# A change to a kernel

A Trainium2 kernel in Tile for eight cores. Each change is traced through the code before it is run; then its result is given, and at the end why.

## The inputs

From the reference program:

~~~python
kernel_name = 'mk_adj_resnorm_d4_adj_512_b93380'
~~~

The reference program's inputs, by name, type and shape, before any split over the cores:

~~~text
x: bfloat16 [2708, 512]
adj: bfloat16 [2708, 2708]
L0_gnn_W: bfloat16 [512, 512]
L0_gnn_b: bfloat16 [512]
L1_gnn_W_Q: bfloat16 [512, 512]
L1_gnn_W_K: bfloat16 [512, 512]
L1_gnn_W_V: bfloat16 [512, 512]
L2_gnn_Wq: bfloat16 [512, 512]
L2_gnn_bq: bfloat16 [512]
L2_gnn_Wk: bfloat16 [512, 512]
L2_gnn_bk: bfloat16 [512]
L2_gnn_Wv: bfloat16 [512, 512]
L2_gnn_bv: bfloat16 [512]
L3_gnn_W: bfloat16 [512, 512]
L3_gnn_b: bfloat16 [512]
~~~

## The kernel

This version passes the check below.

~~~python
import math
from concourse import mybir
import concourse.bass as bass
from concourse.libnrt import PhysicalAddress
from concourse.masks import make_identity
from concourse.replica_groups import get_dma_mask_from_physical, logical_to_physical_core_id
F32 = mybir.dt.float32
BF = mybir.dt.bfloat16
HF = mybir.dt.float16
ALU = mybir.AluOpType
ACTF = mybir.ActivationFunctionType
AX = mybir.AxisListType
N = 2708
D = 512
R = 8
L = 339
W = (128, 128, 83)
O = (0, 128, 256)
T = 3
W2 = W[2]
W2L = N - (R - 1) * L - O[2]
REM = N - 2 * R * 128
KU = (R, R, -(-REM // 128))
KT = sum(KU)
KBASE = (0, R, 2 * R)
KL = REM - (KU[2] - 1) * 128
PAD = KT * 128 - N
CB = (0, R * 128, 2 * R * 128)
CW = (R * 128, R * 128, REM)
SL = D // R
ISQ = 1.0 / math.sqrt(D)
GROUPS = [list(range(8))]
MESH = ("core_a", "core_b", "hbm")
def input_shard_spec():
    return {
        "L0_gnn_W": (MESH, None),
        "L1_gnn_W_K": (MESH, None),
        "L2_gnn_Wk": (None, MESH),
        "L2_gnn_Wv": (MESH, None),
    }
def kernel(tc, ins, outs):
    nc = tc.nc
    adj, x, out = ins["adj"], ins["x"], outs[0]
    pid = nc.sync.partition_id()
    with (
        tc.sbuf_pool(name="cst", bufs=1) as cst,
        tc.sbuf_pool(name="big", bufs=1) as big,
        tc.sbuf_pool(name="wk", bufs=3) as wk,
        tc.tile_pool(name="dram", bufs=1, space=bass.MemoryType.DRAM) as dram,
        tc.psum_pool(name="tp", bufs=2) as tpp,
        tc.psum_pool(name="acc", bufs=2) as accp,
        tc.psum_pool(name="sps", bufs=4) as sp,
        tc.manual_schedule(),
    ):
        nc.scalar.preload_act_table_set("natural_log_exp_and_others")
        def load_w(key, name, tag, eng=nc.sync):
            pool, bufs = (big, 3) if tag == "PT" else (cst, 1)
            w = pool.tile([128, 4, D], BF, name=name, tag=tag, bufs=bufs)
            eng.dma_start(out=w[:], in_=ins[key].rearrange("(c p) d -> p c d", p=128))
            return w
        def load_s(eng, key, name):
            w = cst.tile([SL, D], BF, name=name)
            eng.dma_start(out=w[:], in_=ins[key][:, :])
            return w
        X = [big.tile([128, KU[u], D], BF, name=f"X{u}", tag=f"V{u}") for u in range(T)]
        xr = x[0:R * L - L, :].rearrange("(r l) d -> l r d", l=L)
        wks = load_s(nc.scalar, "L1_gnn_W_K", "wks")
        wq = cst.tile([128, 4, D], BF, name="wq", tag="r0")
        def load_wq(h, eng):
            d = slice(h * 256, h * 256 + 256)
            eng.dma_start(out=wq[:, :, d], in_=ins["L1_gnn_W_Q"].rearrange("(c p) d -> p c d", p=128)[:, :, d])
        load_wq(0, nc.scalar)
        A = big.tile([128, T, N], BF, name="A")
        row0 = pid * L
        HALF = 4 * L
        for n0, n1 in ((0, HALF), (HALF, N)):
            nc.sync.dma_start(out=A[:, 0, n0:n1], in_=adj[bass.ds(row0, 128), n0:n1])
        nc.sync.dma_start(out=A[:, 1, :], in_=adj[bass.ds(row0 + O[1], 128), :])
        row4 = nc.s_assert_within(row0 + (O[2] + W2L) - 4 * (pid // 7), 0, N - (W2 - W2L),
                                  skip_runtime_bounds_check_because="core 7 is moved back by 4 rows")
        def load_a2():
            nc.sync.dma_start(out=A[0:W2L, 2, :], in_=adj[bass.ds(row0 + O[2], W2L), :])
            nc.sync.dma_start(out=A[W2L:W2, 2, :], in_=adj[bass.ds(row4, W2 - W2L), :])
        def load_x(u, r0, r1, eng=nc.sync):
            n = min(r1, 7)
            eng.dma_start(out=X[u][:, r0:n, :], in_=xr[O[u]:O[u] + 128, r0:n, :])
            if r1 == R:
                b = 7 * L + O[u]
                eng.dma_start(out=X[u][:, 7, :], in_=x[b:b + 128, :])
        load_x(0, 0, 2)
        nc.vector.memset(X[2][:, KU[2] - 1, :], 0.0)
        xl = big.tile([128, T, D], BF, name="xl")
        bb = cst.tile([128, 3, D], BF, name="bb")
        def behind(ap):
            gate = dram.tile([1, 1], F32, name="gate")
            nc.sync.dma_start(out=gate[:], in_=ap)
        def load_x2():
            for r in range(R):
                src, n, dst = r * L + O[2], (W2L if r == R - 1 else W2), r * W2
                while n:
                    k, p = divmod(dst, 128)
                    m = min(n, 128 - p)
                    nc.sync.dma_start(out=X[2][p:p + m, k, :], in_=x[src:src + m, :])
                    src, dst, n = src + m, dst + m, n - m
        def load_rest():
            nc.sync.dma_start(out=xl[:, 0:2, :], in_=x[bass.ds(row0, 256), :].rearrange("(t p) d -> p t d", p=128))
            nc.sync.dma_start(out=xl[0:W2L, 2, :], in_=x[bass.ds(row0 + O[2], W2L), :])
            nc.sync.dma_start(out=xl[W2L:W2, 2, :], in_=x[bass.ds(row4, W2 - W2L), :])
            for i, key in enumerate(("L0_gnn_b", "L2_gnn_bv", "L3_gnn_b")):
                nc.sync.dma_start(out=bb[:, i, :], in_=ins[key].rearrange("(o d) -> o d", o=1).to_broadcast([128, D]))
        idb = cst.tile([128, 128], BF, name="idb")
        make_identity(nc, idb[:])
        idh = cst.tile([128, 128], HF, name="idh")
        nc.gpsimd.tensor_copy(idh[:], idb[:])
        idf = cst.tile([128, 128], F32, name="idf")
        nc.gpsimd.tensor_copy(idf[:], idb[:])
        ones = cst.tile([1, 128], BF, name="ones")
        nc.vector.memset(ones[:], 1.0)
        onesf = cst.tile([128, 1], F32, name="onesf")
        nc.vector.memset(onesf[:], 1.0)
        onesg = cst.tile([1, 128], F32, name="onesg")
        nc.vector.memset(onesg[:], 1.0)
        eps = cst.tile([128, 2], F32, name="eps")
        nc.vector.memset(eps[:, 0:1], 1e-5)
        nc.vector.memset(eps[:, 1:2], 1e-8)
        w0t = cst.tile([128, 4, SL], BF, name="w0t")
        pack1 = cst.tile([128, 2 * SL + 1], F32, name="pack1")
        pack = cst.tile([128, 8, SL], BF, name="pack")
        dg = cst.tile([128, T, 3], F32, name="dg")
        dgs = cst.tile([128, 1], F32, name="dgs")
        nc.vector.memset(dg[:], 1.0)
        def spread(dst, src, pattern):
            with tc.collective(replica_groups=GROUPS, shared_outs=[dst], sems=1) as cc:
                inc = cc.remote_dma_broadcast_einops(dst, src, remote_sem=cc.sems[0], repeat=pattern)
                cc.wait_inc(cc.sems[0], inc, acquire=[dst])
        dve, act = nc.vector.tensor_copy, nc.scalar.copy
        Ar = big.tile([128, T, REM + PAD], BF, name="Ar")
        nc.vector.memset(Ar[:, :, REM:REM + PAD], 0.0)
        AT = big.tile([128, KT, L], BF, name="AT")
        SPLIT = (2108, N, 1000)
        def degree(t):
            w = W[t]
            junk = wk.tile([128, N + PAD], BF, name="junk", tag="Pt", bufs=2)
            n, n0 = SPLIT[t], HALF if t == 0 else 0
            for i, (a, b) in enumerate(((n0, n), (0, n0))[::-1] if n0 else ((0, n),)):
                nc.vector.tensor_scalar(out=junk[0:w, a:b], in0=A[0:w, t, a:b], scalar1=1.0, scalar2=0.0, op0=ALU.mult,
                                        op1=ALU.add, accum_out=dg[0:w, t, 2 * i:2 * i + 1])
            if n < N:
                nc.scalar.activation(junk[0:w, n:N], A[0:w, t, n:N], ACTF.Copy, accum_out=dg[0:w, t, 1:2])
        def inv_sqrt_degree(t):
            if t == 0:
                nc.vector.tensor_reduce(out=dgs[:], in_=dg[:, 0, :], op=ALU.add, axis=AX.X)
            elif SPLIT[t] < N:
                nc.vector.tensor_tensor(out=dg[:, t, 0:1], in0=dg[:, t, 0:1], in1=dg[:, t, 1:2], op=ALU.add)
            nc.scalar.activation(lnd[:, t:t + 1], dg[:, t, 0:1] if t else dgs[:], ACTF.Ln, bias=eps[:, 1:2])
            nc.scalar.activation(dis[:, t:t + 1], lnd[:, t:t + 1], ACTF.Exp, scale=-0.5)
        def pack_rest(t):
            w = W[t]
            nc.gpsimd.tensor_copy(Ar[0:w, t, 0:7 * W2].rearrange("p (r f) -> p r f", r=7),
                                  A[0:w, t, 0:7 * L].rearrange("p (r l) -> p r l", r=7)[:, :, O[2]:L])
            nc.gpsimd.tensor_copy(Ar[0:w, t, 7 * W2:REM], A[0:w, t, 7 * L + O[2]:N])
        def transpose_a(t, u, cp, pool=tpp):
            w = W[t]
            ps = pool.tile([128, R, 128], BF, name="tpA", tag={tpp: "tp", sp: "s", accp: "acc"}[pool])
            for j in range(KU[u]):
                src = A[0:w, t, j * L + O[u]:j * L + O[u] + 128] if u < 2 else Ar[0:w, t, j * 128:j * 128 + 128]
                nc.tensor.transpose(ps[:, j, 0:w], src, idb[0:w, 0:w])
            cp(AT[:, KBASE[u]:KBASE[u] + KU[u], O[t]:O[t] + w], ps[:, 0:KU[u], 0:w])
        def transpose_s(src, dst):
            ps = accp.tile([128, 4, SL], BF, name="tpS", tag="acc")
            for c in range(4):
                nc.tensor.transpose(ps[:, c, :], src[:, c * 128:(c + 1) * 128], idb[0:SL, 0:SL])
            nc.scalar.copy(dst, ps[:])
        wqt = big.tile([128, 4, D], BF, name="wqt", tag="PT", bufs=3)
        qs = cst.tile([128, 4], F32, name="qs")
        def transpose_q(c):
            ps = accp.tile([128, D], BF, name="tpW", tag="acc")
            for r in range(4):
                nc.tensor.transpose(ps[:, r * 128:(r + 1) * 128], wq[:, r, c * 128:(c + 1) * 128], idb[:])
            nc.scalar.activation(wqt[:, c, :], ps[:], ACTF.Copy, accum_out=qs[:, c:c + 1])
        dis = cst.tile([128, T], F32, name="dis")
        lnd = cst.tile([128, T], F32, name="lnd")
        disg = [cst.tile([128, R, 1], F32, name=f"disg{u}") for u in range(2)]
        disd = dram.tile([R, W2], F32, name="disd")
        disr = cst.tile([128, KU[2]], F32, name="disr")
        w0g = cst.tile([128, R, 4, SL], BF, name="w0g", tag="G2")
        wkt = cst.tile([128, 4, SL], BF, name="wkt")
        qb = wk.tile([128, 4, 128], BF, name="qb", tag="vl")
        g = {}
        def g1_mean():
            nc.gpsimd.tensor_scalar(out=qs[:], in0=qs[:], scalar1=-1.0 / D, scalar2=None, op0=ALU.mult)
            for c in range(4):
                nc.gpsimd.tensor_scalar(out=qb[:, c, :], in0=idb[:], scalar1=0.0, scalar2=qs[:, c:c + 1],
                                        op0=ALU.mult, op1=ALU.add)
        def g1_product():
            g["p"] = accp.tile([128, 4, SL], F32, name="gps", tag="acc")
            for m in range(4):
                for c in range(4):
                    nc.tensor.matmul(g["p"][:, m, :], lhsT=wqt[:, c, m * 128:(m + 1) * 128], rhs=wkt[:, c, :],
                                     start=(c == 0), stop=False)
                for c in range(4):
                    nc.tensor.matmul(g["p"][:, m, :], lhsT=qb[:, c, :], rhs=wkt[:, c, :], start=False, stop=(c == 3))
        def scale_x(k0, k1):
            for k in range(k0, k1):
                u = 0 if k < R else 1 if k < 2 * R else 2
                j, m = k - KBASE[u], KL if k == KT - 1 else 128
                s = disg[u][0:m, j, :] if u < 2 else disr[0:m, j:j + 1]
                nc.vector.tensor_scalar(out=X[u][0:m, j, :], in0=X[u][0:m, j, :], scalar1=s, scalar2=None,
                                        op0=ALU.mult)
        def xk(k, c):
            u = 0 if k < R else 1 if k < 2 * R else 2
            return X[u][:, k - KBASE[u], c * 128:(c + 1) * 128]
        with tc.collective(replica_groups=GROUPS, shared_outs=[disg[0][:], disg[1][:], disd[:]], sems=3) as cc:
            def send_dis(t):
                if t < 2:
                    return cc.remote_dma_broadcast_einops(disg[t][:], dis[:, t:t + 1], remote_sem=cc.sems[t],
                                                          repeat="R p f -> S p R f")
                return cc.remote_dma_broadcast_einops(disd[:], dis[0:W2, 2:3], remote_sem=cc.sems[2],
                                                      repeat="R p f -> S R (p f)")
            transpose_s(wks, wkt[:])
            transpose_q(0)
            transpose_q(1)
            degree(0)
            inv_sqrt_degree(0)
            pack_rest(0)
            inc0 = send_dis(0)
            cc.wait_inc(cc.sems[0], inc0, acquire=[disg[0][:]])
            behind(dis[0:1, 0:1])
            load_x(0, 2, 4)
            load_x(0, 4, 8)
            load_a2()
            w0s = load_s(nc.sync, "L0_gnn_W", "w0s")
            load_wq(1, nc.sync)
            transpose_a(0, 0, dve)
            transpose_a(0, 1, act)
            transpose_a(0, 2, act, sp)
            degree(1)
            inv_sqrt_degree(1)
            pack_rest(1)
            inc1 = send_dis(1)
            cc.wait_inc(cc.sems[1], inc1, acquire=[disg[1][:]])
            behind(dis[0:1, 1:2])
            load_x(1, 0, 4)
            load_x(1, 4, 8)
            load_x2()
            transpose_a(1, 0, dve, sp)
            transpose_a(1, 1, act)
            transpose_a(1, 2, act)
            scale_x(0, 8)
            degree(2)
            inv_sqrt_degree(2)
            pack_rest(2)
            inc2 = send_dis(2)
            cc.wait_inc(cc.sems[2], inc2, acquire=[disd[:]])
        dflat = disd[:, :].rearrange("r p -> (r p)")
        def load_dis():
            nc.sync.dma_start(out=disr[:, 0:KU[2] - 1],
                                in_=dflat[0:(KU[2] - 1) * 128].rearrange("(k p) -> p k", p=128))
            nc.sync.dma_start(out=disr[0:KL, KU[2] - 1:KU[2]],
                                in_=dflat[(KU[2] - 1) * 128:REM].rearrange("(p k) -> p k", k=1))
        gm = cst.tile([128, 2], F32, name="gm")
        gx = cst.tile([1, 1], F32, name="gx")
        pack1g = cst.tile([128, R, 2 * SL + 1], F32, name="pack1g")
        def g1_absmax():
            nc.vector.tensor_reduce(out=gm[:, 0:1], in_=g["p"][:], op=ALU.max, axis=AX.XY, apply_absolute_value=True)
        def g1_max():
            g["m"] = accp.tile([128, 128], F32, name="mps", tag="acc")
            nc.tensor.matmul(g["m"][0:1, :], lhsT=gm[:, 0:1], rhs=idf[:], start=True, stop=True)
            nc.vector.tensor_reduce(out=gx[:], in_=g["m"][0:1, :], op=ALU.max, axis=AX.X)
            nc.vector.tensor_scalar(out=gx[:], in0=gx[:], scalar1=1e-30, scalar2=None, op0=ALU.max)
        def g1_scale():
            mps = g["m"]
            nc.tensor.matmul(mps[:, 0:1], lhsT=onesg[:], rhs=gx[:], start=True, stop=True)
            nc.vector.reciprocal(gm[:, 1:2], mps[:, 0:1])
            nc.vector.tensor_copy(pack1[:, 2 * SL:2 * SL + 1], mps[:, 0:1])
            nc.vector.tensor_scalar(out=pack1[:, 0:2 * SL].bitcast(HF),
                                    in0=g["p"][:].rearrange("p c f -> p (c f)"),
                                    scalar1=gm[:, 1:2], scalar2=None, op0=ALU.mult)
            with tc.collective(replica_groups=GROUPS, shared_outs=[w0g[:], pack1g[:]], sems=2) as cc:
                inc = cc.remote_dma_broadcast_einops(w0g[:], w0t[:], remote_sem=cc.sems[0],
                                                     repeat="R p c f -> S p R c f")
                inc2 = cc.remote_dma_broadcast_einops(pack1g[:], pack1[:], remote_sem=cc.sems[1],
                                                      repeat="R p f -> S p R f")
                cc.wait_inc(cc.sems[0], inc, acquire=[w0g[:]])
                cc.wait_inc(cc.sems[1], inc2, acquire=[pack1g[:]])
        hps = [sp.tile([128, 256], F32, name="hps", tag="s") for c in range(4)]
        def hidden(k0, k1):
            for k in range(k0, k1):
                for c in range(4):
                    nc.tensor.matmul(hps[c][:], lhsT=xk(k, c), rhs=AT[:, k, 0:256],
                                     start=(k == 0), stop=(k == KT - 1))
        load_dis()
        load_rest()
        def load_rest2():
            behind(pack1[0:1, 0:1])
            for name, load in (("wv", lambda: load_w("L1_gnn_W_V", "wv", "r2")),
                               ("wvs", lambda: load_s(nc.sync, "L2_gnn_Wv", "wvs")),
                               ("w2q", lambda: load_w("L2_gnn_Wq", "w2q", "PT"))):
                late[name] = load()
            nc.sync.dma_start(out=wk2s[:], in_=ins["L2_gnn_Wk"].rearrange("(c p) s -> p c s", p=128))
            nc.sync.dma_start(out=bq4[:], in_=ins["L2_gnn_bq"].rearrange("(c p) -> c p", p=128))
        late = {}
        wk2s = cst.tile([128, 4, SL], BF, name="wk2s")
        bq4 = cst.tile([4, 128], BF, name="bq4")
        hidden(0, 6)
        transpose_a(2, 0, dve, accp)
        transpose_a(2, 1, act)
        hidden(6, 7)
        transpose_s(w0s, w0t[:])
        transpose_a(2, 2, dve)
        hidden(7, 8)
        transpose_q(2)
        transpose_q(3)
        g1_mean()
        scale_x(8, 12)
        hidden(8, 11)
        scale_x(12, 16)
        g1_product()
        g1_absmax()
        hidden(11, 13)
        g1_max()
        scale_x(16, 18)
        hidden(13, 15)
        g1_scale()
        load_rest2()
        scale_x(18, KT)
        hidden(15, KT)
        res = {}
        for t in range(T):
            r = wk.tile([128, D], F32, name="res")
            nc.gpsimd.tensor_tensor(out=r[0:W[t], :], in0=xl[0:W[t], t, :], in1=bb[0:W[t], 0, :], op=ALU.add)
            res[0, t] = r
        h0 = big.tile([128, 4, L], BF, name="h0")
        for c in range(4):
            (dve, act)[c % 2](h0[:, c, 0:256], hps[c][:])
        G1 = cst.tile([128, 4, R, SL], HF, name="G1")
        smax = cst.tile([128, 2], F32, name="smax")
        ratio = cst.tile([128, R], F32, name="ratio")
        srs = pack1g[:, :, 2 * SL:2 * SL + 1]
        sc1 = cst.tile([128, 1], F32, name="sc1")
        nsc1 = cst.tile([128, 1], F32, name="nsc1")
        def g1_unpack():
            nc.vector.tensor_reduce(out=smax[:, 0:1], in_=srs, op=ALU.max, axis=AX.XY)
            nc.vector.tensor_scalar(out=sc1[:], in0=smax[:, 0:1], scalar1=ISQ, scalar2=None, op0=ALU.mult)
            nc.vector.tensor_scalar(out=nsc1[:], in0=smax[:, 0:1], scalar1=-ISQ, scalar2=None, op0=ALU.mult)
            nc.vector.reciprocal(smax[:, 1:2], smax[:, 0:1])
            nc.vector.tensor_scalar(out=ratio[:].unsqueeze(2), in0=srs, scalar1=smax[:, 1:2], scalar2=None, op0=ALU.mult)
            for r in range(R):
                part = pack1g[:, r, 0:2 * SL].bitcast(HF).rearrange("p (c f) -> p c f", c=4)
                if r % 2:
                    nc.scalar.activation(G1[:, :, r, :], part, ACTF.Copy, scale=ratio[:, r:r + 1])
                else:
                    nc.vector.tensor_scalar(out=G1[:, :, r, :], in0=part, scalar1=ratio[:, r:r + 1], scalar2=None,
                                            op0=ALU.mult)
        def layernorm(xp, t, odt, name, ebias=None, st=None):
            w = W[t]
            mv = wk.tile([128, 2], F32, name="mv")
            rs = wk.tile([128, 2], F32, name="rs")
            if st is None:
                st = wk.tile([128, 1, 6], F32, name="st")
                nc.vector.bn_stats(out=st[0:w, 0, :], in_=xp[0:w, :])
            nc.vector.bn_aggr(out=mv[0:w, :], in_=st[0:w, :, :].rearrange("p a b -> p (a b)"))
            nc.scalar.activation(rs[0:w, 0:1], mv[0:w, 1:2], ACTF.Ln,
                                 bias=eps[0:w, 0:1] if ebias is None else ebias)
            nc.scalar.activation(rs[0:w, 1:2], rs[0:w, 0:1], ACTF.Exp, scale=-0.5)
            def end():
                xn = wk.tile([128, D], odt, name=name, tag="x", bufs=6)
                nc.vector.tensor_scalar(out=xn[0:w, :], in0=xp[0:w, :], scalar1=mv[0:w, 0:1], scalar2=rs[0:w, 1:2],
                                        op0=ALU.subtract, op1=ALU.mult)
                return xn
            return end
        xs = {1: {}, 2: {}, 3: {}}
        hts = {1: {}, 2: {}, 3: {}}
        def transpose_x(layer, t):
            w = W[t]
            wp = w + w % 2
            ps = tpp.tile([128, 4, wp], HF, name="tpX", tag="tp")
            for c in range(4):
                nc.tensor.transpose(ps[:, c, 0:w], xs[layer][t][0:w, c * 128:(c + 1) * 128], idh[0:w, 0:w])
            ht = wk.tile([128, 4, w], HF, name="ht", tag=f"ht{t}", bufs=2)
            nc.scalar.copy(ht[:], ps[:, :, 0:w])
            hts[layer][t] = ht
        def project(ht, t, w):
            ps = sp.tile([128, D], F32, name="pj", tag="s")
            for c in range(4):
                nc.tensor.matmul(ps[0:W[t], :], lhsT=ht[:, c, :], rhs=w(c), start=(c == 0), stop=(c == 3))
            return ps
        Hs, Vs, tts, vls = {}, {}, {}, {}
        def send_h(layer, u):
            if u < 2:
                H = big.tile([128, R, 4, W[u]], HF, name=f"H{layer}{u}", tag=f"H{u}")
                spread(H[:], hts[layer][u][:], "R p c f -> S p R c f")
                Hs[layer, u] = H[:].rearrange("p r c f -> p c r f")
            else:
                H = big.tile([128, 4, R, W2], HF, name=f"H{layer}{u}", tag=f"H{u}")
                spread(H[:], hts[layer][u][:], "R p c f -> S p c R f")
                Hs[layer, u] = H[:]
        def send_v(layer, u):
            if layer not in Vs:
                Vs[layer] = [big.tile([128, KU[i], D], BF, name=f"V{layer}{i}", tag=f"{'H' if layer == 3 else 'V'}{i}")
                             for i in range(T)]
            V, vl = Vs[layer], vls[layer, u]
            if u < 2:
                spread(V[u][:], vl[:], "R p f -> S p R f")
                return
            nc.vector.memset(V[2][:, KU[2] - 1, :], 0.0)
            vd = dram.tile([R * W2, D], BF, name="vd")
            spread(vd[:], vl[0:W2, :], "R p f -> S (R p) f")
            n = (KU[2] - 1) * 128
            nc.sync.dma_start(out=V[2][:, 0:KU[2] - 1, :], in_=vd[0:n, :].rearrange("(k p) d -> p k d", p=128))
            nc.sync.dma_start(out=V[2][0:KL, KU[2] - 1, :], in_=vd[n:REM, :])
        G2 = cst.tile([128, 4, R, SL], BF, name="G2")
        crl = cst.tile([1, SL], F32, name="crl")
        crow = cst.tile([128, 4], F32, name="crow")
        crd = dram.tile([R, SL], F32, name="crd")
        packg = cst.tile([128, R, 8, SL], BF, name="packg")
        def left(layer, t):
            w, ht = W[t], hts[layer][t]
            ps = accp.tile([128, 4, w], F32, name="tt", tag="acc")
            for c in range(4):
                for k in range(4):
                    gk = (G1 if layer == 1 else G2)[:, k, 2 * c:2 * c + 2, :]
                    nc.tensor.matmul(ps[:, c, :], lhsT=gk, rhs=ht[:, k, :], start=(k == 0), stop=(k == 3))
            tt = wk.tile([128, 4, w], HF if layer == 1 else BF, name="tt", tag=f"tt{t}", bufs=1)
            if layer == 1:
                act(tt[:], ps[:])
            else:
                for c in range(4):
                    nc.scalar.activation(tt[:, c, :], ps[:, c, :], ACTF.Identity, bias=crow[:, c:c + 1], scale=ISQ / 2)
            tts[layer, t] = tt
        def values(layer, t):
            w = W[t]
            ps = project(hts[layer][t], t, (lambda c: late["wv"][:, c, :]) if layer == 1 else (lambda c: packg[:, :, c, :]))
            vl = wk.tile([128, D], BF, name="vl")
            nc.scalar.copy(vl[0:w, :], ps[0:w, :])
            vls[layer, t] = vl
        def end0(t):
            w = W[t]
            ps = sp.tile([128, D], F32, name="y0", tag="s")
            for c in range(4):
                nc.tensor.matmul(ps[0:w, :], lhsT=h0[:, c, O[t]:O[t] + w], rhs=w0g[:, :, c, :],
                                 start=(c == 0), stop=(c == 3))
            xp = wk.tile([128, D], F32, name="xp", bufs=2)
            nc.vector.scalar_tensor_tensor(out=xp[0:w, :], in0=ps[0:w, :], scalar=dis[0:w, t:t + 1],
                                           in1=res[0, t][0:w, :], op0=ALU.mult, op1=ALU.add)
            return xp
        hp2 = accp.tile([128, 4, W2], F32, name="hp2", tag="acc")
        def hidden2(c):
            for k in range(KT):
                nc.tensor.matmul(hp2[:, c, :], lhsT=xk(k, c), rhs=AT[:, k, O[2]:L],
                                 start=(k == 0), stop=(k == KT - 1))
        hidden2(0)
        g1_unpack()
        xp0 = end0(0)
        norm0 = layernorm(xp0, 0, HF, "x1")
        xp1 = end0(1)
        xs[1][0] = norm0()
        hidden2(1)
        hidden2(2)
        transpose_x(1, 0)
        send_h(1, 0)
        norm1 = layernorm(xp1, 1, HF, "x1")
        xs[1][1] = norm1()
        hidden2(3)
        act(h0[:, :, O[2]:L], hp2[:])
        left(1, 0)
        transpose_x(1, 1)
        send_h(1, 1)
        xp2 = end0(2)
        cnt = cst.tile([128, T], F32, name="cnt")
        deg1 = cst.tile([128, T], F32, name="deg1")
        dege = cst.tile([128, T], F32, name="dege")
        cnt2 = cst.tile([128, T, 2], F32, name="cnt2")
        nc.vector.memset(cnt2[:], 1.0)
        db = big.tile([128, T, D], BF, name="db", tag="xl")
        crs = {}
        def count(t):
            w = W[t]
            for h in range(2):
                junk = big.tile([128, N // 2], BF, name="S", bufs=3)
                nc.vector.tensor_scalar(out=junk[0:w, :], in0=A[0:w, t, h * N // 2:(h + 1) * N // 2], scalar1=0.0,
                                        scalar2=0.0, op0=ALU.not_equal, op1=ALU.add, accum_out=cnt2[0:w, t, h:h + 1])
        def count_end():
            nc.vector.tensor_tensor(out=cnt[:], in0=cnt2[:, :, 0], in1=cnt2[:, :, 1], op=ALU.add)
            nc.vector.tensor_scalar(out=cnt[:], in0=cnt[:], scalar1=1.0, scalar2=None, op0=ALU.max)
            nc.vector.tensor_scalar(out=deg1[:], in0=cnt[:], scalar1=1.0, scalar2=None, op0=ALU.add)
            nc.vector.tensor_tensor(out=dege[:], in0=cnt[:], in1=cnt[:], op=ALU.mult)
            nc.vector.tensor_scalar(out=dege[:], in0=dege[:], scalar1=1e-5, scalar2=None, op0=ALU.mult)
            for t in range(T):
                nc.vector.tensor_scalar(out=db[:, t, :], in0=bb[:, 2, :], scalar1=cnt[:, t:t + 1], scalar2=None,
                                        op0=ALU.mult)
        peak = cst.tile([128, T, W2], F32, name="peak")
        peakb = cst.tile([128, 128], BF, name="peakb")
        nc.vector.memset(peakb[:], 0.0)
        peakf = cst.tile([128, W2], F32, name="peakf")
        peakr = cst.tile([128, 1], F32, name="peakr")
        peakd = cst.tile([128, W2], BF, name="peakd")
        onesb = cst.tile([128, 128], BF, name="onesb")
        nc.vector.memset(onesb[:], 1.0)
        onesl = cst.tile([128, 1], BF, name="onesl")
        nc.vector.memset(onesl[:], 0.0)
        nc.vector.memset(onesl[0:KL, :], 1.0)
        def residual(layer, t):
            if layer == 2:
                r = wk.tile([128, D], F32, name="res")
                nc.gpsimd.tensor_tensor(out=r[0:W[t], :], in0=xs[2][t][0:W[t], :], in1=bb[0:W[t], 1, :], op=ALU.add)
                res[2, t] = r
            else:
                res[layer, t] = xs[layer][t]
        class Attention:
            def __init__(self, layer, groups):
                self.layer, self.groups = layer, groups
                self.Pt = [wk.tile([128, N + PAD], BF, name="Pt", bufs=2) for t in range(2)]
                for p in self.Pt:
                    nc.vector.memset(p[:, N:N + PAD], 0.0)
                self.mx = [wk.tile([128, 6], F32, name="mx") for t in range(2)]
                self.nm = [wk.tile([128, T], F32, name="nm") for t in range(2)]
                self.sm = [wk.tile([128, T], F32, name="sm") for t in range(2)]
                self.fs = [wk.tile([128, T], F32, name="f") for t in range(2)]
                self.rss = [wk.tile([128, 5], F32, name="ss") for t in range(T)]
                self.PT = {2: big.tile([128, KT, W2], BF, name="PT", bufs=3)}
                self.ST = big.tile([128, KT, W2], F32, name="ST")
                nc.vector.memset(self.ST[:, KT - 1, :], -1.0e30)
            def scores_short(self, i):
                layer, u, tt, ST = self.layer, self.groups[i], tts[self.layer, 2], self.ST
                H = Hs[layer, u].rearrange("p c r f -> p c (r f)") if u == 2 else Hs[layer, u]
                op = ALU.mult if layer == 1 else ALU.add
                for k0, k1 in ((0, 4), (4, KU[u])):
                    ps = sp.tile([128, 4, W2], F32, name="spt", tag="s")
                    for k in range(k0, k1):
                        m = KL if KBASE[u] + k == KT - 1 else 128
                        for c in range(4):
                            nodes = H[:, c, k, :] if u < 2 else H[:, c, k * 128:k * 128 + m]
                            nc.tensor.matmul(ps[0:m, k - k0, :], lhsT=nodes, rhs=tt[:, c, :], start=(c == 0),
                                             stop=(c == 3))
                    a, b = KBASE[u] + k0, KBASE[u] + k1
                    if b == KT:
                        b -= 1
                        nc.vector.tensor_tensor(out=ST[0:KL, b, :], in0=ps[0:KL, k1 - 1 - k0, :],
                                                in1=AT[0:KL, b, O[2]:L], op=op)
                    nc.vector.tensor_tensor(out=ST[:, a:b, :], in0=ps[:, 0:b - a, :], in1=AT[:, a:b, O[2]:L], op=op)
                nc.vector.tensor_reduce(out=peak[:, i, :], in_=ST[:, KBASE[u]:KBASE[u] + KU[u], :].rearrange("p k f -> p f k"),
                                        op=ALU.max, axis=AX.X)
                if i:
                    nc.vector.tensor_tensor(out=peakb[:, 0:W2] if i == T - 1 else peak[:, i, :], in0=peak[:, i, :],
                                            in1=peak[:, i - 1, :], op=ALU.max)
            def peak_rows(self):
                ps = accp.tile([128, 128], BF, name="pkt", tag="acc")
                nc.tensor.transpose(ps[:], peakb[:], idb[:])
                nc.vector.tensor_reduce(out=peakr[:], in_=ps[:], op=ALU.max, axis=AX.X)
                nc.vector.tensor_scalar(out=peakd[:], in0=idb[:, 0:W2], scalar1=peakr[:], scalar2=None, op0=ALU.mult)
            def shift_short(self):
                ps = accp.tile([128, W2], F32, name="pkb", tag="acc")
                nc.tensor.matmul(ps[:], lhsT=onesb[:], rhs=peakd[:], start=True, stop=True)
                dve(peakf[:], ps[:])
                for i, u in enumerate(self.groups):
                    part = self.ST[:, KBASE[u]:KBASE[u] + KU[u], :]
                    (nc.vector if i == 0 and self.layer == 2 else nc.gpsimd).tensor_tensor(out=part, in0=part,
                                            in1=peakf[:].unsqueeze(1).to_broadcast([128, KU[u], W2]), op=ALU.subtract)
            def exps_short(self, groups):
                for u in groups:
                    part = self.ST[:, KBASE[u]:KBASE[u] + KU[u], :]
                    nc.scalar.activation(self.PT[2][:, KBASE[u]:KBASE[u] + KU[u], :], part, ACTF.Exp,
                                         scale=sc1[:] if self.layer == 1 else 2.0)
            def scores(self, i, t, between=None):
                layer, w, u = self.layer, W[t], self.groups[i]
                H, Pt, mx, nm, sm, fs = Hs[layer, u], self.Pt[t], self.mx[t], self.nm[t], self.sm[t], self.fs[t]
                S = big.tile([128, R * 128], F32, name="S", bufs=3)
                pss = {}
                def products(g):
                    ps = pss[g] = sp.tile([128, 4, W[u]], F32, name="sps", tag="s")
                    for c in range(4):
                        nc.tensor.matmul(ps[0:w, :, :], lhsT=tts[layer, t][:, c, :], rhs=H[:, c, 4 * g:4 * g + 4, :],
                                         start=(c == 0), stop=(c == 3))
                if between:
                    products(0)
                    products(1)
                    between()
                for g in range(2):
                    if not between:
                        products(g)
                    ps = pss[g]
                    if u < 2:
                        src = ps[0:w, :, :]
                        if g == 0:
                            av = A[0:w, t, 0:4 * L].rearrange("p (r l) -> p r l", r=4)[:, :, O[u]:O[u] + 128]
                        else:
                            av = A[0:w, t, O[u] + 4 * L - 211:O[u] + 4 * L - 211 + 4 * L].rearrange(
                                "p (r l) -> p r l", r=4)[:, :, 211:L]
                        sv = S[0:w, g * 512:g * 512 + 512].rearrange("p (r f) -> p r f", r=4)
                    else:
                        c0 = g * 4 * W2
                        c1 = min(c0 + 4 * W2, REM)
                        src = ps[0:w, :, :].rearrange("p r f -> p (r f)")[:, 0:c1 - c0]
                        av = Ar[0:w, t, c0:c1]
                        sv = S[0:w, c0:c1]
                    nc.vector.tensor_tensor_reduce(
                        out=sv, in0=src, in1=av, scale=1.0 if layer == 1 else 2.0, scalar=-3.0e38,
                        op0=ALU.mult if layer == 1 else ALU.add, op1=ALU.max,
                        accum_out=mx[0:w, 2 * i + g:2 * i + g + 1])
                nu = nm[0:w, i:i + 1]
                neg = wk.tile([128, 6], F32, name="neg")
                nc.vector.tensor_scalar(out=neg[0:w, 0:2 * i + 2], in0=mx[0:w, 0:2 * i + 2],
                                        scalar1=nsc1[0:w, :] if layer == 1 else -1.0, scalar2=3.0e38, op0=ALU.mult,
                                        op1=ALU.min, accum_out=nu)
                if i == T - 1:
                    nc.scalar.activation(fs[0:w, :], nm[0:w, :], ACTF.Exp, bias=nu, scale=-1.0)
                nc.scalar.activation(Pt[0:w, CB[u]:CB[u] + CW[u]], S[0:w, 0:CW[u]], ACTF.Exp, bias=nu,
                                     scale=sc1[0:w, :] if layer == 1 else 1.0, accum_out=sm[0:w, i:i + 1])
            def total(self, t):
                w, ss = W[t], self.rss[t]
                nc.vector.tensor_tensor_reduce(out=ss[0:w, 0:T], in0=self.sm[t][0:w, :], in1=self.fs[t][0:w, :],
                                               scale=1.0, scalar=0.0, op0=ALU.mult, op1=ALU.add,
                                               accum_out=ss[0:w, 3:4])
                nc.vector.reciprocal(ss[0:w, 4:5], ss[0:w, 3:4])
                nc.vector.tensor_scalar(out=ss[0:w, 0:T], in0=self.fs[t][0:w, :], scalar1=ss[0:w, 4:5], scalar2=None,
                                        op0=ALU.mult)
            def transpose_p(self, t, i, cp, pool=(tpp, "tp")):
                w, u = W[t], self.groups[i]
                if i == 0:
                    self.PT[t] = big.tile([128, KT, w], BF, name="PT", bufs=3)
                PT = self.PT[t]
                ps = pool[0].tile([128, R, w + w % 2], BF, name="tpP", tag=pool[1])
                for j in range(KU[u]):
                    k = KBASE[u] + j
                    nc.tensor.transpose(ps[:, j, 0:w], self.Pt[t][0:w, k * 128:k * 128 + 128], idb[0:w, 0:w])
                cp(PT[:, KBASE[u]:KBASE[u] + KU[u], :], ps[:, 0:KU[u], 0:w])
            def add(self, xp, ps, t, i):
                w = W[t]
                nc.vector.scalar_tensor_tensor(out=xp[0:w, :], in0=ps, scalar=self.rss[t][0:w, i:i + 1],
                                               in1=(res[self.layer, t] if i == 0 else xp)[0:w, :], op0=ALU.mult,
                                               op1=ALU.add)
            def begin(self):
                for t in range(T):
                    residual(self.layer, t)
            def apply(self, t, hooks, pool=(accp, "acc")):
                w, V = W[t], Vs[self.layer]
                xp = wk.tile([128, D], F32, name="xp", bufs=2)
                k = 0
                for i, u in enumerate(self.groups):
                    pv = pool[0].tile([128, D], F32, name="pv", tag=pool[1])
                    for j in range(KU[u]):
                        nc.tensor.matmul(pv[0:w, :], lhsT=self.PT[t][:, KBASE[u] + j, :], rhs=V[u][:, j, :],
                                         start=(j == 0), stop=(j == KU[u] - 1))
                        for hook in hooks.get(k, ()):
                            hook()
                        k += 1
                    self.add(xp, pv[0:w, :], t, i)
                return xp
            def apply_short(self, t, hooks, pool=(accp, "acc")):
                w, V, PT = W[t], Vs[self.layer], self.PT[t]
                ks = [(u, j) for u in self.groups for j in range(KU[u])]
                done = 0
                pv = pool[0].tile([128, 4, w], F32, name="pvt", tag=pool[1])
                part = peak[:, 0, :]
                for c in range(4):
                    if c == 1:
                        nc.vector.tensor_reduce(out=part, in_=PT[:, 0:KT - 1, :].rearrange("p k f -> p f k"), op=ALU.add,
                                                axis=AX.X)
                    for n, (u, j) in enumerate(ks):
                        nc.tensor.matmul(pv[:, c, :], lhsT=V[u][:, j, c * 128:(c + 1) * 128], rhs=PT[:, KBASE[u] + j, :],
                                         start=(n == 0), stop=(n == KT - 1))
                    while done < KT * (c + 1) // 4:
                        for hook in hooks.get(done, ()):
                            hook()
                        done += 1
                ob = wk.tile([128, 4, w], BF, name="ob", tag="ob", bufs=2)
                act(ob[:], pv[:])
                def end():
                    sums = tpp.tile([128, 1], F32, name="sums", tag="tp")
                    nc.tensor.matmul(sums[0:w, :], lhsT=part, rhs=onesf[:], start=True, stop=False)
                    nc.tensor.matmul(sums[0:w, :], lhsT=PT[:, KT - 1, :], rhs=onesl[:], start=False, stop=True)
                    nc.vector.reciprocal(self.rss[t][0:w, 0:1], sums[0:w, :])
                    xp = wk.tile([128, D], F32, name="xp", bufs=2)
                    ps = tpp.tile([128, 4, 128], BF, name="tpO", tag="tp")
                    for c in range(4):
                        nc.tensor.transpose(ps[0:w, c, :], ob[:, c, :], idb[:])
                    self.add(xp, ps[0:w, :, :].rearrange("p c f -> p (c f)"), t, 0)
                    return xp
                return end
            def norm(self, xp, t):
                xs[self.layer + 1][t] = layernorm(xp, t, HF, f"x{self.layer + 1}")()
            def finish(self, tiles, after, extra=lambda: None):
                tp, nl = self.transpose_p, self.layer + 1
                self.scores_short(1)
                self.scores_short(2)
                if self.layer == 1:
                    self.begin()
                free = (sp, "s")
                self.scores(1, 0)
                if self.layer == 1:
                    self.scores(2, 0)
                    self.peak_rows()
                    tp(0, 0, act)
                    self.scores(1, 1)
                    tp(0, 1, dve)
                    self.shift_short()
                    self.scores(2, 1)
                    tp(0, 2, act)
                else:
                    self.scores(2, 0, self.peak_rows)
                    tp(0, 0, dve)
                    self.shift_short()
                    self.exps_short(self.groups[0:2])
                    self.scores(1, 1)
                    self.exps_short(self.groups[2:3])
                    tp(0, 1, act)
                    self.begin()
                    self.scores(2, 1)
                    tp(0, 2, dve)
                tp(1, 0, dve, free)
                tp(1, 1, act, free)
                self.total(0)
                a, b, c = tiles
                late = {}
                def run(t, hooks, *pool):
                    if t == 2:
                        end = self.apply_short(t, hooks, *pool)
                        late[0] = lambda: layernorm(end(), t, HF, f"x{nl}")
                    else:
                        xp = self.apply(t, hooks, *pool)
                        xs[nl][t] = layernorm(xp, t, HF, f"x{nl}")()
                def next_rows(t):
                    first, last = (14, 17) if t != 2 else (15, 18)
                    hooks = {first: [lambda: transpose_x(nl, t)], last: [lambda: after(t)]}
                    if t == 2:
                        def begin():
                            late[1] = late[0]()
                        def end():
                            xs[nl][t] = late[1]()
                        hooks[2], hooks[6] = [begin], [end]
                    return hooks
                run(a, {6: [extra], 12: [lambda: tp(1, 2, act), lambda: self.total(1)]})
                run(b, next_rows(a), free)
                return self.apply(c, next_rows(b), free)
        values(1, 0)
        norm2 = layernorm(xp2, 2, HF, "x1")
        left(1, 1)
        xs[1][2] = norm2()
        count(0)
        count(1)
        values(1, 1)
        transpose_x(1, 2)
        send_h(1, 2)
        bqp = tpp.tile([128, 4], BF, name="bqp", tag="tp")
        nc.tensor.transpose(bqp[:], bq4[:], idb[0:4, 0:4])
        bqt = cst.tile([128, 4], BF, name="bqt")
        act(bqt[:], bqp[:])
        transpose_s(late["wvs"], pack[:, 0:4, :])
        g2 = sp.tile([128, 4, SL], F32, name="g2", tag="s")
        for m in range(4):
            for c in range(4):
                nc.tensor.matmul(g2[:, m, :], lhsT=late["w2q"][:, c, m * 128:(m + 1) * 128], rhs=wk2s[:, c, :],
                                 start=(c == 0), stop=(c == 3))
        act(pack[:, 4:8, :], g2[:])
        crp = accp.tile([128, SL], F32, name="crp", tag="acc")
        for c in range(4):
            nc.tensor.matmul(crp[0:1, :], lhsT=bqt[:, c:c + 1], rhs=wk2s[:, c, :], start=(c == 0), stop=(c == 3))
        nc.scalar.mul(crl[:], crp[0:1, :], ISQ / 2)
        at = Attention(1, (0, 1, 2))
        at.scores(0, 0)
        count(2)
        left(1, 2)
        values(1, 2)
        for u in range(T):
            send_v(1, u)
        at.scores(0, 1)
        at.scores_short(0)
        w3 = load_w("L3_gnn_W", "w3", "r0")
        def extra():
            at.exps_short(at.groups)
            count_end()
            spread(packg[:], pack[:], "R p c f -> S p R c f")
            nc.gpsimd.tensor_copy(G2[:], packg[:, :, 4:8, :].rearrange("p r c f -> p c r f"))
            spread(crd[:], crl[:], "R p f -> S R (p f)")
            nc.sync.dma_start(out=crow[:], in_=crd[:, :].rearrange("r f -> (r f)").rearrange("(c p) -> p c", p=128))
        xp1 = at.finish((0, 2, 1), lambda t: send_h(2, t), extra)
        norm1 = layernorm(xp1, 1, HF, "x2")
        left(2, 0)
        xs[2][1] = norm1()
        values(2, 0)
        left(2, 2)
        transpose_x(2, 1)
        send_h(2, 1)
        values(2, 2)
        at = Attention(2, (0, 2, 1))
        at.scores(0, 0)
        at.scores_short(0)
        left(2, 1)
        values(2, 1)
        for u in (0, 2, 1):
            send_v(2, u)
        at.scores(0, 1)
        dxs = {}
        def begin3(t):
            w = W[t]
            ps = project(hts[3][t], t, lambda c: w3[:, c, :])
            vl = wk.tile([128, D], BF, name="vl")
            act(vl[0:w, :], ps[0:w, :])
            vls[3, t] = vl
            cr = wk.tile([128, D], BF, name="cr")
            if w < 128:
                nc.vector.memset(cr[:], 0.0)
            nc.vector.scalar_tensor_tensor(out=cr[0:w, :], in0=ps[0:w, :], scalar=deg1[0:w, t:t + 1],
                                           in1=db[0:w, t, :], op0=ALU.mult, op1=ALU.add)
            crs[t] = cr
            dx = wk.tile([128, D], F32, name="dx", tag="res")
            nc.scalar.activation(dx[0:w, :], xs[3][t][0:w, :], ACTF.Copy, scale=cnt[0:w, t:t + 1])
            dxs[t] = dx
            send_v(3, t)
        def begin3_last(t):
            cr = wk.tile([128, D], BF, name="cr")
            vl = wk.tile([128, D], BF, name="vl")
            dx = wk.tile([128, D], F32, name="dx", tag="res")
            V, d = Vs[3][t], [slice(0, 256), slice(256, 512)]
            ps = [accp.tile([128, 256], F32, name="pj", tag="acc") for h in range(2)]
            for h in range(2):
                for c in range(4):
                    nc.tensor.matmul(ps[h][:], lhsT=hts[3][t][:, c, :], rhs=w3[:, c, d[h]], start=(c == 0), stop=(c == 3))
                act(vl[:, d[h]], ps[h][:])
            with tc.collective(replica_groups=GROUPS, shared_outs=[V[:]], sems=2) as cc:
                for h in range(2):
                    inc = cc.remote_dma_broadcast_einops(V[:, :, d[h]], vl[:, d[h]], remote_sem=cc.sems[h],
                                                         repeat="R p f -> S p R f")
                    cc.wait_inc(cc.sems[h], inc, acquire=[V[:, :, d[h]]])
            for h in range(2):
                nc.vector.scalar_tensor_tensor(out=cr[:, d[h]], in0=ps[h][:], scalar=deg1[:, t:t + 1],
                                               in1=db[:, t, d[h]], op0=ALU.mult, op1=ALU.add)
            nc.scalar.activation(dx[:], xs[3][t][:], ACTF.Copy, scale=cnt[:, t:t + 1])
            crs[t], dxs[t], vls[3, t] = cr, dx, vl
        at.norm(at.finish((2, 0, 1), begin3), 1)
        avs = [[sp.tile([128, 256], F32, name="av", tag="s") for h in range(2)] for t in range(2)]
        order = (2, 0, 1)
        def pool3(u, t, hooks={}):
            for j in range(KU[u]):
                for h in range(2):
                    nc.tensor.matmul(avs[t][h][:], lhsT=AT[:, KBASE[u] + j, O[t]:O[t] + 128],
                                     rhs=Vs[3][u][:, j, h * 256:h * 256 + 256],
                                     start=(u == order[0] and j == 0), stop=False)
                if j in hooks:
                    hooks[j]()
        def pool3_last(u, t, h):
            d = slice(h * 256, h * 256 + 256)
            nc.tensor.matmul(avs[t][h][:], lhsT=idb[:], rhs=crs[t][:, d], start=False, stop=False)
            for j in range(KU[u]):
                nc.tensor.matmul(avs[t][h][:], lhsT=AT[:, KBASE[u] + j, O[t]:O[t] + 128], rhs=Vs[3][u][:, j, d],
                                 start=False, stop=(j == KU[u] - 1))
        Og = [big.tile([W[u], R, D], BF, name=f"O{u}", tag=f"V{u}") for u in range(T)]
        pool3(2, 0)
        pool3(2, 1)
        transpose_x(3, 1)
        pool3(0, 0, {2: lambda: begin3_last(1)})
        pool3(0, 1)
        pts = {}
        def short3(us, c):
            d = slice(c * 128, c * 128 + 128)
            if us[0] == order[0]:
                pts[c] = accp.tile([128, W2], F32, name="avt", tag="acc")
                nc.tensor.matmul(pts[c][:], lhsT=crs[2][:, d], rhs=idb[:, 0:W2], start=True, stop=False)
            for u in us:
                for j in range(KU[u]):
                    nc.tensor.matmul(pts[c][:], lhsT=Vs[3][u][:, j, d], rhs=AT[:, KBASE[u] + j, O[2]:L],
                                     start=False, stop=(u == order[-1] and j == KU[u] - 1))
        orr = out[0:(R - 1) * L, :].rearrange("(r l) d -> l r d", l=L)
        os = {}
        with tc.collective(replica_groups=GROUPS, shared_outs=[o[:] for o in Og], sems=T) as cc:
            cuts = (0, 3, 4)
            back = [tpp.tile([128, cuts[h + 1] - cuts[h], 128], BF, name="tpO", tag="tp") for h in range(2)]
            ob = wk.tile([128, 4, W2], BF, name="ob", tag="ob", bufs=2)
            sth = [wk.tile([128, 2, 6], F32, name="sth") for t in range(T)]
            xps = {}
            def last3(c, us=order):
                short3(us, c)
                nc.scalar.activation(ob[:, c, :], pts[c][:], ACTF.Relu)
            def turn(c):
                nc.tensor.transpose(back[c // 3][0:W2, c % 3, :], ob[:, c, :], idb[:])
            def half(t, h):
                w = W[t]
                d = slice(h * 256, h * 256 + 256) if t < 2 else slice(cuts[h] * 128, cuts[h + 1] * 128)
                if not h:
                    xps[t] = wk.tile([128, D], F32, name="xp", bufs=2)
                if t < 2:
                    nc.vector.scalar_tensor_tensor(out=xps[t][:, d], in0=avs[t][h][:], scalar=0.0, in1=dxs[t][:, d],
                                                   op0=ALU.max, op1=ALU.add)
                else:
                    nc.vector.tensor_tensor(out=xps[t][0:w, d], in0=back[h][0:w, :, :].rearrange("p c f -> p (c f)"),
                                            in1=dxs[t][0:w, d], op=ALU.add)
                nc.vector.bn_stats(out=sth[t][0:w, h, :], in_=xps[t][0:w, d])
            def norm3(t):
                return layernorm(xps[t], t, BF, "xo", dege[0:W[t], t:t + 1], sth[t])
            pool3_last(1, 0, 0)
            half(0, 0)
            pool3_last(1, 0, 1)
            half(0, 1)
            norm = norm3(0)
            pool3_last(1, 1, 0)
            os[0] = norm()
            half(1, 0)
            pool3_last(1, 1, 1)
            half(1, 1)
            last3(0)
            norm = norm3(1)
            os[1] = norm()
            last3(1)
            turn(0)
            last3(2)
            turn(1)
            short3(order[0:2], 3)
            turn(2)
            half(2, 0)
            last3(3, order[2:3])
            turn(3)
            half(2, 1)
            os[2] = norm3(2)()
            for arm in tc.SwitchCoreId([mybir.EngineType.Pool]):
                rank = arm.logical % R
                def core(r):
                    return logical_to_physical_core_id(arm.logical - rank + r, arm.node_id_4)
                to = PhysicalAddress.from_phys(core(0), node_id=arm.node_id_4)
                if not rank:
                    cc.wait_entry_barrier(synchronizes=[o[:] for o in Og])
                for t in range(T):
                    if rank:
                        cc.remote_dma(Og[t][:, rank, :], os[t][0:W[t], :], remote_sem=cc.sems[t], pid=to.pnc,
                                      routing_id=to.rid, dma_engine_mask=get_dma_mask_from_physical(arm.pa.phys, to.phys))
                    else:
                        total = sum(get_dma_mask_from_physical(core(r), to.phys).bit_count() for r in range(1, R))
                        cc.wait_inc(cc.sems[t], total, acquire=[Og[t][:]])
        with tc.If(pid == 0):
            def store_own(t):
                nc.sync.dma_start(out=out[O[t]:O[t] + W[t], :], in_=os[t][0:W[t], :])
            def store_others(t):
                if t < 2:
                    b = O[t] + 128
                    rows = out[b:b + (R - 1) * L, :].rearrange("(r l) d -> l r d", l=L)[L - 128:L, :, :]
                    nc.sync.dma_start(out=rows, in_=Og[t][:, 1:R, :])
                    return
                nc.sync.dma_start(out=orr[O[t]:O[t] + W[t], 1:R - 1, :], in_=Og[t][:, 1:R - 1, :])
                base = (R - 1) * L + O[t]
                nc.sync.dma_start(out=out[base:base + W2L, :], in_=Og[t][0:W2L, R - 1, :])
            store_own(0)
            store_others(0)
            store_own(1)
            store_others(1)
            store_own(2)
            store_others(2)
~~~

## The check

Each version is built for the chip and then run in the instruction-level simulator with its race detector on. The run must end, and the outputs must be finite and agree with the reference within bounds. A version can fail by a data race, a semaphore race, a deadlock, NaN or inf, wrong values, a read of memory that it has not written, or a refusal by the build. The simulator fills memory that was never written with NaN and refuses most reads of bytes that still belong to an earlier tile. Tile gives a tile its slot at its first write; tiles of one tag take their slots in the order in which the code first writes them, while other ready work may be reordered; a deadlock over slots is found when the kernel is built.

## Change 1, to the kernel above

~~~diff
--- before.py
+++ after.py
@@ -137,7 +137,7 @@
         Ar = big.tile([128, T, REM + PAD], BF, name="Ar")
         nc.vector.memset(Ar[:, :, REM:REM + PAD], 0.0)
         AT = big.tile([128, KT, L], BF, name="AT")
-        SPLIT = (2108, N, 1000)
+        SPLIT = (2108, 1450, 1850)
         def degree(t):
             w = W[t]
             junk = wk.tile([128, N + PAD], BF, name="junk", tag="Pt", bufs=2)
@@ -232,8 +232,13 @@
             w0s = load_s(nc.sync, "L0_gnn_W", "w0s")
             load_wq(1, nc.sync)
             transpose_a(0, 0, dve)
-            transpose_a(0, 1, act)
+            transpose_a(0, 1, dve)
             transpose_a(0, 2, act, sp)
+            transpose_a(1, 0, dve, sp)
+            scale_x(0, 2)
+            transpose_a(1, 1, act)
+            transpose_a(1, 2, act)
+            scale_x(2, 4)
             degree(1)
             inv_sqrt_degree(1)
             pack_rest(1)
@@ -243,10 +248,7 @@
             load_x(1, 0, 4)
             load_x(1, 4, 8)
             load_x2()
-            transpose_a(1, 0, dve, sp)
-            transpose_a(1, 1, act)
-            transpose_a(1, 2, act)
-            scale_x(0, 8)
+            scale_x(4, 8)
             degree(2)
             inv_sqrt_degree(2)
             pack_rest(2)
~~~

### Trace

1. The hunks, in order.
   - `SPLIT` goes from `(2108, N, 1000)` to `(2108, 1450, 1850)`. This moves column ranges of `degree(1)` and `degree(2)` between VectorE and ScalarE, touching `junk` and `dg[:, 1, 0:2]`, `dg[:, 2, 0:2]`.
   - `transpose_a(0, 1, act)` becomes `dve`: another engine evacuates one `tp` bank.
   - Three calls, `transpose_a(1, 0..2)`, and `scale_x(0, 2)`, `scale_x(2, 4)` now stand before `degree(1)`. They touch tags `s` and `tp`, `AT`, `A`, `Ar`, `X[0]`, `disg[0]`.
   - After `load_x2()` the three transposes are removed and `scale_x(0, 8)` becomes `scale_x(4, 8)`.

2. SPLIT for t = 1. VectorE sums `A[:, 1, 0:1450]` into `dg[:, 1, 0:1]`. Since 1450 < 2708, ScalarE now runs `nc.scalar.activation(junk[0:w, n:N], ..., accum_out=dg[0:w, t, 1:2])` on 1258 columns. Does the second part reach the degree? `elif SPLIT[t] < N:` now holds for t = 1 and adds `dg[:, t, 1:2]` into `dg[:, t, 0:1]`, so the sum is whole. For t = 2 the parts are 1850 and 858 columns, over 83 rows; rows 83 to 127 keep the 1.0 of `nc.vector.memset(dg[:], 1.0)`, so the full-height add reads written data. Closed.

3. Engine change in `transpose_a(0, 1, dve)`. It copies PSUM bf16 `[128, 8, 128]` to SBUF `AT[:, 8:16, 0:128]`. VectorE may read PSUM in any dtype at element alignment, as the Trainium skill's PSUM page states. The tile is 8·128·2 = 2048 bytes, one bank. Legal.

4. `scale_x(0, 2)` and `scale_x(2, 4)`. These multiply `X[0][:, j, :]` by `disg[0][:, j, :]` for j = 0..3. Is `disg[0]` present? `cc.wait_inc(cc.sems[0], inc0, acquire=[disg[0][:]])` stands earlier. Is X present? `load_x(0, 0, 2)`, `load_x(0, 2, 4)` and `load_x(0, 4, 8)` are all issued earlier, and Tile's tracked dependence makes VectorE wait for them. The three calls cover 0..7 once each, with `scale_x(4, 8)`. Nothing in `hidden(0, 6)` comes earlier. VectorE now waits for all cores' first send before `degree(1)`; that send needs only `degree(0)` on each core, so there is no cycle.

5. `transpose_a(1, 0, dve, sp)` and `transpose_a(1, 1, act)`. For u < 2 the source is `A[0:w, t, j * L + O[u]:...]`, with t = 1. Row block 1 was loaded by `nc.sync.dma_start(out=A[:, 1, :], ...)` near the top, so it is written before. The last trip of u = 1 is j = 7: columns 2373+128 = 2501 to 2629, within 2708. Slots: tag `s` has four, with one taken by `transpose_a(0, 2, act, sp)`, and the four `hps` come later. Closed.

6. `transpose_a(1, 2, act)`. Here u = 2, so the source is `Ar[0:w, t, j * 128:j * 128 + 128]` with t = 1. Who writes `Ar[:, 1, :]` before this read? Constants: REM = 2708 − 2048 = 660, KU[2] = 6, PAD = 22·128 − 2708 = 108.
   - `nc.vector.memset(Ar[:, :, REM:REM + PAD], 0.0)` writes columns 660..767 only.
   - `pack_rest(0)` writes `Ar[0:w, 0, ...]`, another block.
   - `pack_rest(1)` writes columns 0..580 and 581..659 of block 1, but stands after `degree(1)` and `inv_sqrt_degree(1)`, which themselves stand after the moved call.
   
   In the earlier version the call came after `pack_rest(1)`; it now precedes it.

7. Trips of that loop. At j = 0 the transpose reads columns 0..127 of block 1, none written. At j = 3, 384..511, none written. At j = 5, 640..767: 640..659 unwritten and 660..767 zero. Could Tile order the read after `pack_rest(1)`? Dependence follows program order, so the later GpSimd write becomes a write-after-read: it waits for the transposes. `tc.manual_schedule()` appears in the context list, and no line moves the write ahead. No earlier use of `Ar` as a tile exists, and its slot is already held from the memset, so the build has no slot cycle here.

8. What follows from the read. The bytes are uninitialised and NaN-filled. They pass through the transposes into `ps`, then by `cp` into `AT[:, 16:22, 128:256]`, and `hidden(15, KT)` would multiply them into `hps`. That is a downstream NaN; the read itself comes first.

9. Remaining places. The removed block carried no wait; `behind(dis[0:1, 1:2])` and the sends stay. `transpose_a(2, 2, dve)` still follows `pack_rest(2)`. Nothing else fails.

10. Weighing. The fault in step 6 occurs on every core and every schedule: PE reads `Ar[:, 1, 0:660]` before any instruction has written it. NaN in `AT` and the outputs is its consequence and ranks second. The forecast is a read of memory never written.

Verdict before the run: it reads memory that it has not written, or goes out of bounds (chance of passing: 2 in 100).

### Result

The version produced NaN or inf.

~~~text
concourse.bass_interp.WorkerFailure: Worker process crashed during simulation: 1 (exit code 1), 2 (exit code 1), 3 (exit code 1), 4 (exit code 1), 5 (exit code 1), 6 (exit code 1), 7 (exit code 1), 8 (exit code 1)
Worker 1 raised bass_rust.NonfiniteError: tpA_264 has 84480 nan elements, 85.9375%
(The other workers' errors are in this exception's `raised`, and on stderr.)
~~~

## Trying a fix

Step 6 found this fault. In `tpA_264` the 84480 NaN elements are 128 rows by the 660 unwritten columns of `Ar[:, 1, :]`; 85.9375% is 660 of the 768 transposed columns. Moving `pack_rest(1)` ahead supplies them and keeps the transpose early.

~~~diff
--- before.py
+++ after.py
@@ -235,4 +235,5 @@
             transpose_a(0, 1, dve)
             transpose_a(0, 2, act, sp)
+            pack_rest(1)
             transpose_a(1, 0, dve, sp)
             scale_x(0, 2)
@@ -242,5 +243,4 @@
             degree(1)
             inv_sqrt_degree(1)
-            pack_rest(1)
             inc1 = send_dis(1)
             cc.wait_inc(cc.sems[1], inc1, acquire=[disg[1][:]])
~~~

`pack_rest(1)` reads only `A[:, 1, :]`, already loaded, and fills columns 0 to 659; the memset holds the rest, so all six transposes read written data. GpSimd still sends `dis` for t = 0 first, so no new cycle arises, and no tile is added. The remaining risk is a hidden fault in the new `SPLIT` or in the early scaling, whose inputs are all produced earlier. A pass is likely. Chance of passing: 93 in 100.

The patched version passed the check.

The pass confirms that filling block 1 first closes the fault; it was not run on a chip. It cures: the transposes read real data, and the order added is the one they need. The change is kept whole, but `pack_rest(1)` loses its place behind `degree(1)`: ScalarE's share of that sum follows `transpose_a(1, 2, act)`, which needs the copy. `transpose_a(2, 2, dve)` already follows `pack_rest(2)`, so no other place needs mending.

## Why change 1 failed

The deciding rule is the checker's: memory never written holds NaN. Dependences follow code order, so a writer that stands later waits for the read and cannot supply it. Before the change, `pack_rest(1)` stood ahead of all three transposes of block 1, and that order protected `transpose_a(1, 2, act)`, the only one of them that reads `Ar`.

On a chip the same order transposes whatever bytes SBUF holds into `AT[:, 16:22, 128:256]`, which `hidden` multiplies and no later line rewrites, so results would be wrong (not run). The printed code shows that harm.

The trace in hindsight. Step 6 decided the cause, and steps 7 and 8 followed the unwritten columns into `AT`.

Step 10, "ranks second", is false: the read was not refused, and the NaN it produced was the first error reported.

Step 4, "that send needs only `degree(0)`", is false: `send_dis(0)` sends `dis[:, 0:1]`, which `inv_sqrt_degree(0)` writes. There is still no cycle.

Step 7, "No earlier use of `Ar` as a tile exists", is false: the memset, `pack_rest(0)` and `transpose_a(0, 2, act, sp)` use it earlier.

The counts in steps 2, 5, 6 and 7 recount correctly. The patched version keeps the new `SPLIT`, the `dve` evacuation and the early `scale_x` calls, which settles those doubts in the check.

To carry over. When a transpose is moved earlier, find the writer of each source it can select, here `Ar` for u = 2 and `A` for u < 2, and confirm that this writer still stands before it in the code.
